# A change to a kernel

A Trainium2 kernel in raw Bass. Each change is traced through the code before it is run; then its result is given, and at the end why.

## The inputs

The reference program's inputs, by name, type and shape:

~~~text
L0_attn_x: float32 [1, 1024, 256]
L0_attn_wq: float32 [256, 256]
L0_attn_wk: float32 [256, 256]
L0_attn_wv: float32 [256, 256]
L0_attn_wo: float32 [256, 256]
L0_ffn_gate_weight: float32 [64, 256]
L0_ffn_w_gate: float32 [64, 256, 96]
L0_ffn_w_up: float32 [64, 256, 96]
L0_ffn_w_down: float32 [64, 96, 256]
~~~

## The kernel

This version passes the check below. Parts that the changes do not touch are left out, as marked.

~~~python
from contextlib import ExitStack
import concourse.bass as bass
from concourse import mybir
F32 = mybir.dt.float32
F32R = mybir.dt.float32r
BF16 = mybir.dt.bfloat16
I32 = mybir.dt.int32
U32 = mybir.dt.uint32
ALU = mybir.AluOpType
ACT = mybir.ActivationFunctionType
AX = mybir.AxisListType
P = 128
N = 1024
D = 256
NT = N // P
DC = D // P
H = 16
DK = D // H
HG = 4
G = H // HG
VW = 32
VC = 20
E = 64
K = 8
I = 96
W_ROW = DC * 2 * I
EXTRA = 32
CAP = P + EXTRA
EG = 4
NG = E // EG
SPARE_AT = E * P
SPILL_AT = E * CAP
SPILL_GROUPS = 16
XROWS = SPILL_AT + SPILL_GROUPS * EG * P
FILLED = SPILL_AT + EG * P
GBUFS = 4
FILL = 8 * P
FILLS = -(-XROWS // FILL)
Y_FILL = 6 * P
Y_FILLS = (XROWS - FILLED) // Y_FILL
MASKED = -1.0e30
TAKEN = -3.0e38
EPS = 1e-5
LN_BATCHES = (0, 2, 5, NT)
BOUNDED = "the table is made of experts clamped to E - 1"
B_BANKS, PV_BANK, A_BANKS = (0, 1, 2), 3, (5, 6, 7)
RING, GU_BANKS, EXTRA_BANK = (0, 1, 2), (5, 3), 7
HALF = N // 2
CT = NT // 2
AHEAD = HG * 12
FIRST_STEPS = 6
OUT_START = 12
NEG_LAG = 2
STAGE_DMAS = 5
SLOTS = 3
BEFORE_EXPERTS = 2
def a_units(i):
    width = (i + 1) * P
    return [(0, width)] if width <= 512 else [(0, 512), (512, width - 512)]
def halves(kt):
    return [(max(kt * P, lo), lo + HALF) for lo in (0, HALF) if kt * P < lo + HALF]
def attention_order():
    stream = []
    for g in range(G):
        tiles = list(reversed(range(NT)))
        if g == 0:
            tiles = tiles[CT:] + tiles[:CT]
        for n, i in enumerate(tiles):
            for j in range(HG):
                stream.append((i + 1, [("max", g, i, j, u) for u in range(len(a_units(i)))]))
                if j == NEG_LAG and n == CT:
                    stream.append((0, [("neg", g, tiles[0] // CT)]))
                if j == NEG_LAG and n == 0 and g > 1:
                    stream.append((0, [("neg", g - 1, 0)]))
        if g in (0, G - 1):
            stream.append((0, [("neg", g, tiles[-1] // CT)]))
    group_work = HG * NT * (NT + 1) // 2
    at, taken = {}, 0
    for g in range(-1, G + 1):
        weight = [step + 1 + (step or (NT if g > 0 else 0)) for step in range(NT)]
        for step in range(NT):
            for j in range(HG):
                here = at[(g, step, j)] = []
                if step == 1 and j == HG - 1 and g >= 1:
                    here += [("post", g - 1, q) for q in range(2)]
                if (g, step, j) == (0, 7, 3):
                    here.append(("table",))
                if g == G - 1 and step * HG + j >= OUT_START:
                    n = step * HG + j - OUT_START
                    here += [("att", n)] if n < NT else []
                    here += [("out", n - 1)] if 1 <= n <= NT else []
                if g < 0:
                    first = HG * CT * (CT + 1) // 2
                    share = first * (j + 1) // HG if step == 0 else \
                        first + (group_work + AHEAD - first) * min(step, FIRST_STEPS) // FIRST_STEPS
                else:
                    share = group_work * (g + 1) + AHEAD + group_work * (
                        sum(weight[:step]) * HG + weight[step] * (j + 1)) // (sum(weight) * HG)
                while stream and (taken < share or stream[0][0] == 0):
                    work, units = stream.pop(0)
                    taken += work
                    here += units
    return at
def ring_order():
    order = [("x", 0, 0), ("x", 0, 1)]
    for n in range(NG + 1):
        for p in range(2):
            order += [("x", n + 1, p)] if n < NG else []
            order += [("y", n, p)]
    return order
def build(nc, x, cos, sin, w_in, w_out, w_gu, w_down, out):
    ctx = ExitStack()
    with ctx:
        def sb(name, shape, dt=F32):
            return ctx.enter_context(nc.sbuf_tensor(name, shape, dt))
        def sem(name):
            return ctx.enter_context(nc.semaphore(name))
        def dram(name, shape, dt=F32):
            return nc.dram_tensor(name, shape, dt).ap()
        WIN = 3 * D + E
        LUMP = 2 * P
        qk_parts = dram("qk_parts", [2 * D, 2, N])
        xd = dram("expert_rows", [XROWS, D])
        yd = dram("expert_results", [XROWS, D])
        x_sb = sb("x_sb", [P, NT, D])
        rows = sb("rows", [P, NT, D])
        w_out_sb = sb("w_out_sb", [P, DC, D])
        ident = sb("ident", [P, P])
        ones = sb("ones", [P, P])
        ident_b = sb("ident_b", [P, P], BF16)
        ones_b = sb("ones_b", [P, P], BF16)
        zero_b = sb("zero_b", [P, P], BF16)
        before_b = sb("before_b", [P, P], BF16)
        mask_kq = sb("mask_kq", [P, P], BF16)
        mask_qk = sb("mask_qk", [P, 512], BF16)
        zero = sb("zero", [P, 512])
        part = sb("part", [P, 1])
        stats = sb("stats", [P, NT, 6])
        moments = sb("moments", [P, NT, 2])
        rstd = sb("rstd", [P, NT])
        var_eps = sb("var_eps", [P, NT])
        minus_half = sb("minus_half", [P, NT])
        v_aug = sb("v_aug", [P, NT, H, VC])
        mx = sb("mx", [P, 2, 2, HG, CT])
        mx_low = sb("mx_low", [P, 2, HG, CT])
        neg_hi = sb("neg_hi", [HG * CT, 2, 2, P], F32R)
        neg_lo = sb("neg_lo", [HG * CT, 2, 2, P], F32R)
        att_raw = sb("att_raw", [P, N])
        rec = sb("rec", [P, 4, HG])
        att = sb("att", [P, NT, D])
        logits = sb("logits", [P, NT, E])
        top_v = sb("top_v", [P, NT, K])
        slot_map = sb("slot_map", [P, NT, E])
        chosen = sb("chosen", [P, NT, E], BF16)
        weight_map = sb("weight_map", [P, NT, E])
        top_s = sb("top_s", [P, NT])
        top_r = sb("top_r", [P, NT])
        slot_f = sb("slot_f", [P, NT, K])
        slot_i = sb("slot_i", [P, NT, K], I32)
        w_raw = sb("w_raw", [P, NT, K])
        w_tok = sb("w_tok", [P, NT, K])
        first_main = sb("first_main", [P, E])
        to_spare = sb("to_spare", [P, E])
        to_spill = sb("to_spill", [P, E])
        cnt = sb("cnt", [P, E])
        n_i = sb("n_i", [P, 2, E], I32)
        n_e = sb("n_e", [P, E])
        t_end = sb("t_end", [P, E])
        t_beg = sb("t_beg", [P, E])
        is_le = sb("is_le", [P, E])
        col = sb("col", [P, 1])
        col_i = sb("col_i", [P, 3], I32)
        col_f = sb("col_f", [P, 2])
        spread = sb("spread", [P, 2, P])
        table_gi = sb("table_gi", [1, 2 * EG * SPILL_GROUPS], I32)
        steps_f = sb("steps_f", [P, 1])
        steps_n = sb("steps_n", [P, 2], I32)
        steps_i = sb("steps_i", [P, 1], I32)
        att_flat = att[:, :, :].rearrange("p t d -> p (t d)")
        map_a = att_flat[:, 0:NT * E].rearrange("p (t e) -> p t e", e=E)
        map_b = att_flat[:, NT * E:2 * NT * E].rearrange("p (t e) -> p t e", e=E)
        rows_flat = rows[:, :, :].rearrange("p t d -> p (t d)")
        attT_first = rows_flat[:, 0:N]
        attT = rows_flat[:, N:2 * N]
        front = ExitStack()
        def front_sb(name, shape, dt=F32):
            return front.enter_context(nc.sbuf_tensor(name, shape, dt))
        cos_sb = front_sb("cos_sb", [P, NT, DK])
        sin_sb = front_sb("sin_sb", [P, NT, DK])
        w_in_sb = front_sb("w_in_sb", [P, DC, WIN])
        xnT = front_sb("xnT", [P, DC, N])
        rope_c = front_sb("rope_c", [P, 2, 2 * D])
        rope_s = front_sb("rope_s", [P, 2, 2 * D])
        qk_rot = front_sb("qk_rot", [P, 2, 2 * D])
        front.close()
        probs = sb("probs", [P, 2, HG, N])
        probs_flat = probs[:, :, :, :].rearrange("p b h n -> p (b h n)")
        g_first = sb("gate_up_first", [P, EG * W_ROW])
        d_first = sb("down_first", [P, EG * D])
        x_first = sb("rows_first", [P, (EG + 1) * D])
        at = [EG * W_ROW, EG * D, (EG + 1) * D]
        wgu = [g_first[:, :], probs_flat[:, 0:at[0]]]
        wdn = [d_first[:, :], probs_flat[:, at[0]:at[0] + at[1]]]
        xe = [x_first[:, :], probs_flat[:, at[0] + at[1]:sum(at)]]
        same = probs_flat[:, sum(at):sum(at) + NT * E].rearrange("p (t e) -> p t e", e=E)
        slot0 = [sb("qz0", [P, 2, HG, HALF], F32R), sb("kz0", [P, 2, HG, HALF], F32R)]
        second = ExitStack()
        slot1 = [second.enter_context(nc.sbuf_tensor(name, [P, 2, HG, HALF], F32R)) for name in ("qz1", "kz1")]
        second.close()
        work = sb("work", [P, 2 * 2 * HG * HALF])
        xT_size, y_size, h_size = EG * DC * CAP, EG * D, 2 * CAP
        xT = [work[:, b * xT_size:(b + 1) * xT_size].rearrange("p (e c n) -> p e c n", e=EG, c=DC) for b in range(2)]
        y_at = 2 * xT_size
        y_sb = [work[:, y_at + b * y_size:y_at + (b + 1) * y_size] for b in range(2)]
        yx_at = y_at + 2 * y_size
        yx_sb = [work[:, yx_at + b * D:yx_at + (b + 1) * D] for b in range(2)]
        h_at = yx_at + 2 * D
        def hidden_part(n):
            return work[0:I, h_at + n * h_size:h_at + (n + 1) * h_size].rearrange("p (e n) -> p e n", e=2)
        th, sg, hh = ([hidden_part(2 * a + p) for p in range(2)] for a in range(3))
        gathered = [work[:, b * K * D:(b + 1) * K * D].rearrange("p (k d) -> p k d", d=D) for b in range(GBUFS)]
        third = ExitStack()
        part_hi = third.enter_context(nc.sbuf_tensor("part_hi", [P, 2, 4, LUMP], F32R))
        part_lo = third.enter_context(nc.sbuf_tensor("part_lo", [P, 2, 4, LUMP], F32R))
        third.close()
        slot2 = [sb("qz2", [P, 2, HG, HALF], F32R), sb("kz2", [P, 2, HG, HALF], F32R)]
        qz = [slot0[0], slot1[0], slot2[0]]
        kz = [slot0[1], slot1[1], slot2[1]]
        ps = ctx.enter_context(nc.psum_tensor("ps", [P, 8, 512], F32))
        s_x = [sem(f"x_loaded{t}") for t in range(NT)]
        s_wqk = sem("qk_weights_loaded")
        s_w = sem("weights_loaded")
        s_rope_tab = sem("rope_tables_loaded")
        s_const = sem("constants_ready")
        s_pchain = sem("pool_chain")
        s_vchain = sem("vector_chain")
        s_zero = sem("zeros_ready")
        s_ones = sem("ones_ready")
        s_clear = [sem(f"spare_rows_set{b}") for b in range(SLOTS)]
        s_filled = sem("expert_rows_zeroed")
        s_yfilled = sem("spill_results_zeroed")
        s_var = sem("variances_ready")
        s_rstd = sem("rstd_ready")
        s_ident = sem("identity_ready")
        s_xn = sem("rows_normalised")
        s_xT = sem("rows_transposed")
        s_xTe = sem("xnT_ready")
        s_proj = sem("qk_projected")
        s_projv = sem("v_projected")
        s_vlog = sem("v_and_logits_out")
        s_rope = sem("rope_products")
        s_rot = sem("qk_rotated")
        s_qkT = sem("qk_transposed")
        s_hi = sem("hi_ready")
        s_lo = sem("lo_ready")
        s_parts = [sem(f"parts_stored{b}") for b in range(2)]
# ... lines 257 to 307 left out
        CONSTS = 11
        CLEARS = (4, 4, 2)
        a_at = attention_order()
        a_order = [unit for units in a_at.values() for unit in units]
        a_no = {unit: n for n, unit in enumerate(a_order)}
        a_before = sum(len(units) for (g, _, _), units in a_at.items() if g < BEFORE_EXPERTS)
        neg_order = [unit[1:] for unit in a_order if unit[0] == "neg"]
        negs_before = sum(unit[0] == "neg" for unit in a_order[:a_before])
        ring = ring_order()
        ring_no = {turn: n for n, turn in enumerate(ring)}
        def a_bank(unit):
            return ps[:, A_BANKS[a_no[unit] % len(A_BANKS)], :]
# ... lines 320 to 322 left out
        def b_no(g, kt, j, lo=None):
            return b_numbers[(g, kt, j, halves(kt)[-1][0] if lo is None else lo)]
        def head_rows(tile, g, j, tile_no, rows_):
            c, t = divmod(tile_no, CT)
            return tile[g % SLOTS][0:rows_, c, j, t * P:(t + 1) * P]
        def ring_bank(kind, n, p):
            turn = ring_no[(kind, n, p)] if n <= NG else 2 * (kind == "y") + p
            return ps[:, RING[turn % len(RING)], :]
        def wait_ring(eng, kind, n, p):
            turn = ring_no[(kind, n, p)] - len(RING)
            if turn >= 0:
                was, m, q = ring[turn]
                eng.wait_ge(s_Xe[q], m + 1) if was == "x" else eng.wait_ge(s_ye, 2 * m + q + 1)
        def gate_up_banks(p):
            return ps[0:I, GU_BANKS[p]:GU_BANKS[p] + 2, :]
        def token_half(tile, c, row=64):
            return tile[row:P, c, :, :].rearrange("p h n -> p (h n)")
        def loop_groups(eng, more, body):
            with eng.Fori(1, SPILL_GROUPS) as s:
                with eng.If(s <= more):
                    body(s)
        def load_more(eng):
            return eng.value_load(steps_i[0:1, 0:1], min_val=0, max_val=SPILL_GROUPS - 1)
        block = ctx.enter_context(nc.Block())
        @block.sync
        def _(sp):
# ... lines 349 to 356 left out
            def store_parts(m):
                for w, (tile, ready) in enumerate(((part_hi, s_hi), (part_lo, s_lo))):
                    sp.wait_ge(ready, 2 * m + 2)
                    sp.dma_start(qk_parts[:, w, :].rearrange("(b p) n -> p b n", p=P)[:, :, m * LUMP:(m + 1) * LUMP],
                                 tile[:, m % 2, :, :].bitcast(F32)).then_inc(s_parts[m % 2], 16)
# ... lines 362 to 374 left out
            def place_negmax(g, c):
                sp.wait_ge(s_neg, neg_order.index((g, c)) + 1)
                for r, src in ((96, neg_hi), (97, neg_lo)):
                    sp.dma_start(qz[g % SLOTS][r:r + 1, c, :, :].bitcast(F32).rearrange("o h (i q) -> o (h i) q", q=P),
                                 src[:, g % 2, c, :].bitcast(F32)).then_inc(s_negd[g % SLOTS][c], 16)
# ... lines 380 to 390 left out
            def load_gate_up(n):
                sp.dma_start(wgu[n % 2], w_gu[n].rearrange("p e w -> p (e w)")).then_inc(s_wg[n % 2], 16)
            def load_down(n):
                sp.dma_start(wdn[n % 2][0:I, :], w_down[n].rearrange("i e d -> i (e d)")).then_inc(s_wd[n % 2], 16)
            def main_rows(tensor, first):
                return tensor[first:first + EG * P, :].rearrange("(e p) d -> p e d", p=P)
            def load_rows(n):
                b = n % 2
                sp.dma_start(xe[b][:, 0:EG * D].rearrange("p (e d) -> p e d", d=D),
                             main_rows(xd, n * EG * P)).then_inc(s_xm[b], 16)
                sp.dma_start(xe[b][:, EG * D:(EG + 1) * D],
                             xd[SPARE_AT + n * P:SPARE_AT + (n + 1) * P, :]).then_inc(s_xx[b], 16)
            def stage_last():
                sp.wait_ge(s_bp, b_no(0, 0, HG - 1) + 1)
                stage(3, 1)
                stage(3, 0)
# ... lines 407 to 419 left out
            load_rows(0)
            sp.wait_ge(s_pv, BEFORE_EXPERTS * NT)
            load_rows(1)
            load_gate_up(1)
# ... lines 424 to 437 left out
            def spill_rows(first):
                sp.dma_start(xe[0][:, 0:EG * D].rearrange("p (e d) -> p e d", d=D),
                             xd[bass.ds(first, EG * P), :].rearrange("(e p) d -> p e d", p=P)).then_inc(s_spill, 16)
            def store_pair(n, p, first):
                sp.wait_ge(s_ye, n * 2 + p + 1)
                b = n % 2 if isinstance(n, int) else 0
                sp.dma_start(yd[bass.ds(first, 2 * P), :].rearrange("(e p) d -> p e d", p=P),
                             y_sb[b][:, p * 2 * D:(p + 1) * 2 * D].rearrange("p (e d) -> p e d", d=D),
                             ).then_inc(s_yst[b], 16)
            def store_spare(n):
                sp.wait_ge(s_yxe, n + 1)
                sp.dma_start(yd[SPARE_AT + n * P:SPARE_AT + (n + 1) * P, :], yx_sb[n % 2]).then_inc(s_yxst[n % 2], 16)
# ... lines 450 to 477 left out
            def spill_group(s):
                sp.wait_ge(s_yst[0], s * 32 + 16 * NG)
                spill_weights(s * (2 * EG))
                spill_rows(s * (EG * P) + SPILL_AT)
                for p in range(2):
                    store_pair(s + NG, p, s * (EG * P) + (SPILL_AT + p * 2 * P))
# ... lines 484 to 499 left out
            def link(ins):
                chained[0] += 1
                ins.then_inc(s_pchain, 1)
                pool.wait_ge(s_pchain, chained[0])
# ... lines 504 to 508 left out
            def spare_keys(b, w):
                pool.memset(token_half(kz[b], w, 0).bitcast(F32), 1.0).then_inc(s_clear[b], 1)
            def spare_queries(b, w):
                pool.memset(token_half(qz[b], w, 0).bitcast(F32), 0.0).then_inc(s_clear[b], 1)
# ... lines 513 to 575 left out
        def _(act):
# ... lines 577 to 579 left out
            def zeros(lo, hi, n):
                return zero[lo:hi, :].rearrange("p (a n) -> p a n", a=1).to_broadcast([hi - lo, n, 512])
            def fill(n):
                r = n * FILL
                count = min(FILL, XROWS - r) // (2 * P)
                act.dma_start(xd[r:r + count * 2 * P, :].rearrange("(p a b) d -> p a (b d)", p=P, b=2),
                              zeros(0, P, count)).then_inc(s_filled, 16)
            def fill_results(n):
                r = FILLED + n * Y_FILL
                act.dma_start(yd[r:r + Y_FILL, :].rearrange("(p a b) d -> p a (b d)", p=P, b=2),
                              zeros(0, P, Y_FILL // (2 * P))).then_inc(s_yfilled, 16)
            def spare_queries(b, w):
                act.activation(token_half(qz[b], w).rearrange("p (a n) -> p a n", n=512), zeros(64, P, HG),
                               ACT.Copy).then_inc(s_clear[b], 1)
            spare_queries(0, 0)
            spare_queries(0, 1)
            def xT_out(t):
                act.wait_ge(s_xT, t + 1)
                act.activation(xnT[:, :, t * P:(t + 1) * P],
                               ps[:, t % 2, 0:DC * P].rearrange("p (c n) -> p c n", n=P), ACT.Copy).then_inc(s_xTe, 1)
            def v_out(t):
                act.wait_ge(s_projv, t + 1)
                bank = ps[:, 4 + t % 2, :]
                act.activation(logits[:, t, :], bank[:, D:D + E], ACT.Copy)
                act.activation(v_aug[:, t, :, 0:DK], bank[:, 0:D].rearrange("p (h c) -> p h c", c=DK),
                               ACT.Copy).then_inc(s_vlog, 1)
            def hi_out(t):
                m = t // 2
                act.wait_ge(s_qkT, t + 1)
                if m >= 2:
                    act.wait_ge(s_parts[m % 2], 32 * (m // 2))
                act.activation(part_hi[:, m % 2, :, t % 2 * P:(t % 2 + 1) * P],
                               ps[:, 6 + t % 2, :].rearrange("p (b n) -> p b n", n=P), ACT.Copy).then_inc(s_hi, 1)
# ... lines 613 to 629 left out
            def exps(g, step, j):
                kt = NT - 1 - step
                if step >= 2 or g > 0:
                    act.wait_ge(s_pv, g * NT + step - 1)
                for lo, hi in halves(kt):
                    n = b_no(g, kt, j, lo)
                    act.wait_ge(s_bp, n + 1)
                    act.activation(probs[:, step % 2, j, lo:hi],
                                   ps[:, B_BANKS[n % len(B_BANKS)], lo % HALF:(hi - 1) % HALF + 1],
                                   ACT.Exp, scale=DK ** -0.5).then_inc(s_be, 1)
            def att_out(g):
                act.wait_ge(s_pv, (g + 1) * NT)
                if g >= 1:
                    act.wait_ge(s_ap, a_no[("post", g - 1, 1)] + 1)
                act.activation(att_raw[:, :], ps[:, PV_BANK:PV_BANK + 2, :].rearrange("p a b -> p (a b)"),
                               ACT.Copy).then_inc(s_acc, 1)
            def tanh(n, p, width):
                act.wait_ge(s_gu, n * 2 + p + 1)
                act.activation(th[p][:, :, 0:width], gate_up_banks(p)[:, :, 0:width], ACT.Tanh,
                               scale=0.5).then_inc(s_th, 1)
            def xT_pair(n):
                act.wait_ge(s_X, n * 2 + 1)
                if isinstance(n, int) and n >= 2:
                    act.wait_ge(s_gu, 2 * n - 3)
                act.activation(xT[n % 2 if isinstance(n, int) else 0][:, 0:2, :, 0:P],
                               ring_bank("x", n if isinstance(n, int) else NG + 1, 0)
                               .rearrange("p (e c n) -> p e c n", e=2, c=DC), ACT.Copy).then_inc(s_Xe[0], 1)
            def result(n, p):
                b = n % 2 if isinstance(n, int) else 0
                act.wait_ge(s_dn, n * 2 + p + 1)
                if isinstance(n, int) and n >= 2:
                    act.wait_ge(s_yst[b], 32 * (n // 2))
                act.activation(y_sb[b][:, p * 2 * D:(p + 1) * 2 * D],
                               ring_bank("y", n if isinstance(n, int) else NG + 1, p), ACT.Copy).then_inc(s_ye, 1)
            def spare_result(n):
                act.wait_ge(s_dnx, n + 1)
                if n >= 2:
                    act.wait_ge(s_yxst[n % 2], 16 * (n // 2))
                act.activation(yx_sb[n % 2], ps[:, EXTRA_BANK, D:2 * D], ACT.Copy).then_inc(s_yxe, 1)
# ... lines 669 to 682 left out
                def spill_group(s):
                    xT_pair(s + NG)
                    for p in range(2):
                        tanh(s + NG, p, P)
                    for p in range(2):
                        result(s + NG, p)
                loop_groups(act, more, spill_group)
            for g in range(G):
                if g == BEFORE_EXPERTS:
                    att_out(g - 1)
                    experts()
                for step in range(NT):
# ... lines 695 to 700 left out
                    if g == 0 and step == 0:
                        act.wait_ge(s_d, 1)
                        act.activation(weight_map[:, :, :], weight_map[:, :, :], ACT.Exp).then_inc(s_e, 1)
                    if g > 0 and step == 0 and g != BEFORE_EXPERTS:
                        att_out(g - 1)
            att_out(G - 1)
# ... lines 707 to 710 left out
        def _(pe):
            def x_transpose(t):
                pe.wait_ge(s_xn, t + 1)
                if t >= 2:
                    pe.wait_ge(s_xTe, t - 1)
                for c in range(DC):
                    last = pe.transpose(ps[:, t % 2, c * P:(c + 1) * P], rows[:, t, c * P:(c + 1) * P], ident[:, :])
                last.then_inc(s_xT, 1)
            def project(t):
                pe.wait_ge(s_xTe, t + 1)
                if t >= 2:
                    pe.wait_ge(s_rope, 3 * (t - 1))
                for c in range(DC):
                    last = pe.matmul(ps[:, 2 + t % 2, 0:2 * D], xnT[:, c, t * P:(t + 1) * P],
                                     w_in_sb[:, c, 0:2 * D], start=(c == 0), stop=(c == DC - 1))
                last.then_inc(s_proj, 1)
            def project_v(t):
                if t >= 2:
                    pe.wait_ge(s_vlog, t - 1)
                for c in range(DC):
                    last = pe.matmul(ps[:, 4 + t % 2, 0:WIN - 2 * D], xnT[:, c, t * P:(t + 1) * P],
                                     w_in_sb[:, c, 2 * D:WIN], start=(c == 0), stop=(c == DC - 1))
                last.then_inc(s_projv, 1)
            def qk_transpose(t):
                pe.wait_ge(s_rot, t + 1)
                if t >= 2:
                    pe.wait_ge(s_lo, t - 1)
                for b in range(4):
                    last = pe.transpose(ps[:, 6 + t % 2, b * P:(b + 1) * P], qk_rot[:, t % 2, b * P:(b + 1) * P],
                                        ident[:, :])
                last.then_inc(s_qkT, 1)
# ... lines 742 to 755 left out
            def counts():
                pe.wait_ge(s_chosen, 1)
                for t in range(NT):
                    pe.matmul(ps[:, 3, 0:E], ones_b[:, :], chosen[:, t, :], start=(t == 0), stop=(t == NT - 1))
                for t in range(NT):
                    for s in range(t + 1):
                        last = pe.matmul(ps[:, 4, t * E:(t + 1) * E], before_b[:, :] if s == t else ones_b[:, :],
                                         chosen[:, s, :], start=(s == 0), stop=(s == t))
                last.then_inc(s_cnt, 1)
            counts()
            pe.wait_ge(s_lo, NT)
            def a_free(unit):
                n = a_no[unit]
                if n >= len(A_BANKS):
                    pe.wait_ge(s_ad, n - len(A_BANKS) + 1)
                return a_bank(unit)
            def max_scores(g, i, j, u):
                lo, width = a_units(i)[u]
                if (j, u) == (0, 0):
                    for c in range(1 if g == 0 and i < CT else 2):
                        pe.wait_ge(s_staged[g % SLOTS][c], 16 * STAGE_DMAS * (g // SLOTS + 1))
                    pe.wait_ge(s_clear[g % SLOTS], CLEARS[g % SLOTS])
                bank = a_free(("max", g, i, j, u))
                pe.matmul(bank[:, 0:width], head_rows(qz, g, j, i, 96), kz[g % SLOTS][0:96, lo // HALF, j, 0:width],
                          start=True, stop=True).then_inc(s_ap, 1)
            def neg_transpose(g, c):
                bank = a_free(("neg", g, c))
                if c == 1:
                    pe.wait_ge(s_mx, g + 1)
                else:
                    pe.wait_ge(s_ad, a_no[("max", g, 0, HG - 1, 0)] + 1)
                pe.transpose(bank[0:HG * CT, 0:P], mx[:, g % 2, c, :, :].rearrange("p h i -> p (h i)"),
                             ident[:, :]).then_inc(s_ap, 1)
# ... lines 789 to 820 left out
            def post(g, q):
                bank = a_free(("post", g, q))
                pe.wait_ge(s_acc, g + 1)
                for t in range(4):
                    last = pe.transpose(bank[:, t * P:(t + 1) * P], att_raw[:, (4 * q + t) * P:(4 * q + t + 1) * P],
                                        ident[:, :])
                last.then_inc(s_ap, 1)
            def spread_columns():
                bank = a_free(("table",))
                pe.wait_ge(s_ones, 1)
                pe.wait_ge(s_spread, 1)
                pe.matmul(bank[:, 0:2 * P], ones[:, :], spread[:, :, :].rearrange("p a b -> p (a b)"),
                          start=True, stop=True).then_inc(s_ap, 1)
            def att_transpose(t):
                bank = a_free(("att", t))
                pe.wait_ge(s_att, 4)
                pe.transpose(bank[:, 0:P], att[:, t, 0:P], ident[:, :]).then_inc(s_ap, 1)
            def out_first(t):
                bank = a_free(("out", t))
                pe.wait_ge(s_ad, a_no[("att", t)] + 1)
                pe.matmul(bank[:, 0:D], attT_first[:, t * P:(t + 1) * P], w_out_sb[:, 0, :],
                          start=True, stop=True).then_inc(s_ap, 1)
            def pair_rows(n, p):
                b = n % 2 if isinstance(n, int) else 0
                bank = ring_bank("x", n if isinstance(n, int) else NG + 1, p)
                for e in range(2):
                    for c in range(DC):
                        last = pe.transpose(bank[:, (2 * e + c) * P:(2 * e + c + 1) * P],
                                            xe[b][:, (2 * p + e) * D + c * P:(2 * p + e) * D + (c + 1) * P], ident[:, :])
                last.then_inc(s_X, 1)
            def transpose_pair(n, p):
                if p == 0 and n < NG:
                    pe.wait_ge(s_xm[n % 2], 16 * (n // 2 + 1))
                if p == 0 and n == NG:
                    pe.wait_ge(s_spill, 16 * (2 * EG + 1))
                wait_ring(pe, "x", n, p)
                pair_rows(n, p)
            def transpose_spare(n):
                pe.wait_ge(s_xx[n % 2], 16 * (n // 2 + 1))
                if n >= 2:
                    pe.wait_ge(s_yxe, n - 1)
                for c in range(DC):
                    last = pe.transpose(ps[:, EXTRA_BANK, c * P:(c + 1) * P],
                                        xe[n % 2][:, EG * D + c * P:EG * D + (c + 1) * P], ident[:, :])
                last.then_inc(s_Xx, 1)
# ... lines 866 to 881 left out
            def down(n, p):
                b = n % 2 if isinstance(n, int) else 0
                pe.wait_ge(s_h, n * 2 + p + 1)
                bank = ring_bank("y", n if isinstance(n, int) else NG + 1, p)
                for e in range(2):
                    last = pe.matmul(bank[:, e * D:(e + 1) * D], hh[p][:, e, 0:P],
                                     wdn[b][0:I, (2 * p + e) * D:(2 * p + e + 1) * D], start=True, stop=True)
                last.then_inc(s_dn, 1)
            def spare_down(n):
                pe.wait_ge(s_Xxe, min(n + 2, NG))
                for e in range(EG):
                    last = pe.matmul(ps[EXTRA * e:EXTRA * (e + 1), EXTRA_BANK, D:2 * D], hh[e // 2][:, e % 2, P:CAP],
                                     wdn[n % 2][0:I, e * D:(e + 1) * D], start=True, stop=True, skip_group_check=True)
                last.then_inc(s_dnx, 1)
            def experts():
# ... lines 897 to 899 left out
                transpose_spare(0)
                pe.wait_ge(s_acc, BEFORE_EXPERTS)
                for n in range(NG + 1):
                    width = CAP if n < NG else P
# ... lines 904 to 920 left out
                def spill_group(s):
                    n = s + NG
                    pe.wait_ge(s_spill, s * (16 * (2 * EG + 1)) + 16 * (2 * EG + 1))
                    for p in range(2):
                        pair_rows(n, p)
                    for p in range(2):
                        gate_up(n, p, P)
                    for p in range(2):
                        down(n, p)
# ... lines 930 to 934 left out
            for g in range(-1, G + 1):
                if g == BEFORE_EXPERTS:
                    for half in range(2):
                        pv(g - 1, NT - 1, half)
                    experts()
                for step in range(NT):
# ... lines 941 to 947 left out
                    for j in range(HG):
# ... lines 949 to 952 left out
                        if j % 2 == 1 and 0 <= g < G and step >= 1:
                            pv(g, step - 1, j // 2)
                        if j % 2 == 1 and g >= 1 and g != BEFORE_EXPERTS and step == 0:
                            pv(g - 1, NT - 1, j // 2)
            for q in range(2):
# ... lines 958 to 968 left out
        def _(dve):
            chained = [0]
            def link(ins):
                chained[0] += 1
                ins.then_inc(s_vchain, 1)
                dve.wait_ge(s_vchain, chained[0])
            def measure(t):
                dve.wait_ge(s_x[t], 16)
                link(dve.bn_stats(stats[:, t, :], x_sb[:, t, :]))
                link(dve.bn_aggr(moments[:, t, :], stats[:, t, :]))
                dve.tensor_scalar(var_eps[:, t:t + 1], moments[:, t, 1:2], EPS, None, ALU.add).then_inc(s_var, 1)
            def normalise(t):
                dve.wait_ge(s_rstd, sum(t >= border for border in LN_BATCHES))
                dve.tensor_scalar(rows[:, t, :], x_sb[:, t, :], moments[:, t, 0:1], rstd[:, t:t + 1],
                                  ALU.subtract, ALU.mult).then_inc(s_xn, 1)
# ... lines 984 to 989 left out
                def table(tab):
                    return tab[:, t, :].rearrange("p (a c) -> p a c", a=1).to_broadcast([P, heads, DK])
# ... lines 992 to 996 left out
            def lo_out(t):
                m = t // 2
                dve.wait_ge(s_hi, t + 1)
                if m >= 2:
                    dve.wait_ge(s_parts[m % 2], 32 * (m // 2))
                here = slice(t % 2 * P, (t % 2 + 1) * P)
                dve.tensor_tensor(part_lo[:, m % 2, :, here], ps[:, 6 + t % 2, :].rearrange("p (b n) -> p b n", n=P),
                                  part_hi[:, m % 2, :, here].bitcast(F32), ALU.subtract).then_inc(s_lo, 1)
            def top(t):
                dve.wait_ge(s_vlog, t + 1)
                dve.max(top_v[:, t, :], logits[:, t, :]).then_inc(s_top, 1)
            def replace(t):
                dve.wait_ge(s_top, t + 1)
                dve.match_replace(slot_map[:, t, :], top_v[:, t, :], logits[:, t, :], TAKEN).then_inc(s_rep, 1)
            for t in range(NT):
                measure(t)
                if t == LN_BATCHES[1] - 1:
                    for first in range(t + 1):
                        normalise(first)
            normalise(LN_BATCHES[1])
            dve.wait_ge(s_rope_tab, 32)
            for t in range(NT):
                rotate(t)
                if t + LN_BATCHES[1] + 1 < NT:
                    normalise(t + LN_BATCHES[1] + 1)
                if t >= 1:
                    lo_out(t - 1)
                    top(t - 1)
                if t >= 2:
                    replace(t - 2)
            top(NT - 1)
            replace(NT - 2)
            lo_out(NT - 1)
            replace(NT - 1)
            def by_expert(vector):
                return vector[:, :].rearrange("p (a e) -> p a e", a=1).to_broadcast([P, NT, E])
            dve.wait_ge(s_const, CONSTS)
            dve.wait_ge(s_rep, NT)
            dve.tensor_scalar(chosen[:, :, :], slot_map[:, :, :], TAKEN, None, ALU.is_equal).then_inc(s_chosen, 1)
            dve.tensor_tensor(weight_map[:, :, :], logits[:, :, :], top_v[:, :, 0:1].to_broadcast([P, NT, E]),
                              ALU.subtract).then_inc(s_d, 1)
            def count_and_map():
                dve.wait_ge(s_cnt, 1)
                dve.wait_ge(s_ones, 1)
                counted = ps[:, 4, :].rearrange("p (t e) -> p t e", e=E)
                link(dve.tensor_copy(cnt[:, :], ps[:, 3, 0:E]))
                link(dve.tensor_scalar(n_i[:, 0, :], cnt[:, :], float(CAP), float(P - 1 - CAP), ALU.max, ALU.add))
                link(dve.tensor_scalar(n_i[:, 1, :], n_i[:, 0, :], P.bit_length() - 1, None, ALU.arith_shift_right))
                link(dve.tensor_scalar(n_e[:, :], n_i[:, 1, :], 0.0, None, ALU.max))
                dve.tensor_tensor_scan(t_end[:, :], ones[:, 0:E], n_e[:, :], 0.0, ALU.mult, ALU.add).then_inc(s_vchain, 1)
                dve.tensor_tensor(slot_map[:, :, :], counted, by_expert(first_main), ALU.add).then_inc(s_vchain, 1)
                chained[0] += 2
                link(dve.scalar_tensor_tensor(map_a, counted, float(P), by_expert(to_spare), ALU.is_ge, ALU.mult))
                link(dve.tensor_tensor(t_beg[:, :], t_end[:, :], n_e[:, :], ALU.subtract))
                link(dve.scalar_tensor_tensor(to_spill[:, :], t_beg[:, :], float(P), to_spill[:, :], ALU.mult, ALU.add))
                link(dve.scalar_tensor_tensor(map_b, counted, float(CAP), by_expert(to_spill), ALU.is_ge, ALU.mult))
                dve.sem_inc(s_smap, 1)
                link(dve.tensor_tensor(slot_map[:, :, :], slot_map[:, :, :], map_a, ALU.add))
                link(dve.tensor_tensor(slot_map[:, :, :], slot_map[:, :, :], map_b, ALU.add))
                link(dve.tensor_tensor(slot_map[:, :, :], slot_map[:, :, :], chosen[:, :, :], ALU.mult))
                for t in range(NT):
                    dve.max(slot_f[:, t, :], slot_map[:, t, :]).then_inc(s_slotf, 1)
                    if t >= 1:
                        dve.wait_ge(s_slotf, t)
                        dve.tensor_scalar(slot_i[:, t - 1, :], slot_f[:, t - 1, :], -1.0, None, ALU.add).then_inc(s_sloti, 1)
                dve.wait_ge(s_slotf, NT)
                dve.tensor_scalar(slot_i[:, NT - 1, :], slot_f[:, NT - 1, :], -1.0, None, ALU.add).then_inc(s_sloti, 1)
            count_and_map()
            def weights():
                dve.wait_ge(s_e, 1)
                link(dve.tensor_tensor(weight_map[:, :, :], weight_map[:, :, :], chosen[:, :, :], ALU.mult))
                link(dve.tensor_reduce(top_s[:, :], weight_map[:, :, :], AX.X, ALU.add))
                link(dve.reciprocal(top_r[:, :], top_s[:, :]))
            def weights_of_rank(k):
                link(dve.tensor_tensor(same, slot_map[:, :, :], slot_f[:, :, k:k + 1].to_broadcast([P, NT, E]),
                                       ALU.is_equal))
                link(dve.tensor_tensor(same, same, weight_map[:, :, :], ALU.mult))
                link(dve.tensor_reduce(w_raw[:, :, k:k + 1].rearrange("p t a -> p (t a)"), same, AX.X, ALU.add))
                if k == K - 1:
                    dve.scalar_tensor_tensor(w_tok[:, :, :], w_raw[:, :, :], 0.5,
                                             top_r[:, :].rearrange("p (t a) -> p t a", a=1).to_broadcast([P, NT, K]),
                                             ALU.mult, ALU.mult).then_inc(s_w8, 1)
            def spill_steps():
                link(dve.tensor_scalar(steps_n[:, 0:1], t_end[:, E - 1:E], 1.0, float(EG - 1), ALU.max, ALU.add))
                link(dve.tensor_scalar(steps_n[:, 1:2], steps_n[:, 0:1], EG.bit_length() - 1, None, ALU.arith_shift_right))
                link(dve.tensor_scalar(steps_f[:, :], steps_n[:, 1:2], -1.0, None, ALU.add))
                link(dve.tensor_copy(steps_i[:, :], steps_f[:, :]))
            def spill_experts():
                link(dve.tensor_scalar(is_le[:, :], t_end[:, :], part[:, 0:1], None, ALU.is_le))
                link(dve.tensor_reduce(col[:, 0:1], is_le[:, :], AX.X, ALU.add))
                link(dve.tensor_scalar(col_i[:, 0:1], col[:, 0:1], float(E - 1), None, ALU.min))
                link(dve.tensor_scalar(col_i[:, 1:2], col_i[:, 0:1], EG.bit_length() - 1, None, ALU.arith_shift_right))
                link(dve.tensor_scalar(col_i[:, 2:3], col_i[:, 0:1], EG - 1, None, ALU.bitwise_and))
                link(dve.tensor_copy(col_f[:, :], col_i[:, 1:3]))
                for a in range(2):
                    last = dve.tensor_scalar(spread[:, a, :], ident[:, :], col_f[:, a:a + 1], None, ALU.mult)
                last.then_inc(s_spread, 1)
            def tables():
                dve.wait_ge(s_ap, a_no[("table",)] + 1)
                bank = a_bank(("table",))
                n = EG * SPILL_GROUPS
                dve.tensor_copy(table_gi[0:1, 0::2], bank[0:1, 0:n])
                dve.tensor_copy(table_gi[0:1, 1::2], bank[0:1, P:P + n]).then_inc(s_table, 1)
                dve.wait_ge(s_table, 1)
                dve.sem_inc(s_ad, 1)
            def use_max(g, i, j, u):
                unit = ("max", g, i, j, u)
                lo, width = a_units(i)[u]
                bank = a_bank(unit)[:, 0:width]
                dve.wait_ge(s_ap, a_no[unit] + 1)
                if lo + width == (i + 1) * P:
                    dve.tensor_tensor_reduce(bank, bank, mask_qk[:, HALF - width:HALF], 1.0, TAKEN, ALU.add, ALU.max,
                                             mx[:, g % 2, i // CT, j, i % CT:i % CT + 1]).then_inc(s_ad, 1)
                else:
                    dve.reduce_max(mx_low[:, g % 2, j, i % CT:i % CT + 1], bank, AX.X).then_inc(s_ad, 1)
                if (i, j, u) == (CT, HG - 1, len(a_units(i)) - 1):
                    dve.wait_ge(s_ad, a_no[unit] + 1)
                    dve.tensor_tensor(mx[:, g % 2, 1, :, :], mx[:, g % 2, 1, :, :], mx_low[:, g % 2, :, :],
                                      ALU.max).then_inc(s_mx, 1)
            def use_neg(g, c):
                unit = ("neg", g, c)
                dve.wait_ge(s_ap, a_no[unit] + 1)
                bank = a_bank(unit)[0:HG * CT, 0:P]
                link(dve.tensor_scalar(neg_hi[:, g % 2, c, :], bank, -1.0, None, ALU.mult))
                dve.scalar_tensor_tensor(neg_lo[:, g % 2, c, :], bank, -1.0, neg_hi[:, g % 2, c, :].bitcast(F32),
                                         ALU.mult, ALU.subtract).then_inc(s_neg, 1)
                dve.wait_ge(s_neg, neg_order.index((g, c)) + 1)
                dve.sem_inc(s_ad, 1)
            def use_post(g, q):
                unit = ("post", g, q)
                dve.wait_ge(s_ap, a_no[unit] + 1)
                bank = a_bank(unit).rearrange("p (t h c) -> p t h c", h=HG, c=VW)
                link(dve.reciprocal(rec[:, :, :].rearrange("p t (h a) -> p t h a", a=1), bank[:, :, :, DK:DK + 1]))
                dve.tensor_tensor(
                    att[:, 4 * q:4 * q + 4, g * HG * DK:(g + 1) * HG * DK].rearrange("p t (h c) -> p t h c", c=DK),
                    bank[:, :, :, 0:DK],
                    rec[:, :, :].rearrange("p t (h a) -> p t h a", a=1).to_broadcast([P, 4, HG, DK]),
                    ALU.mult).then_inc(s_att, 1)
                dve.wait_ge(s_att, 2 * g + q + 1)
                dve.sem_inc(s_ad, 1)
            def use_att(t):
                unit = ("att", t)
                if t == 0:
                    dve.wait_ge(s_scat, 16 * NT * K)
                dve.wait_ge(s_ap, a_no[unit] + 1)
                dve.tensor_copy(attT_first[:, t * P:(t + 1) * P], a_bank(unit)[:, 0:P]).then_inc(s_ad, 1)
            def use_out(t):
                unit = ("out", t)
                dve.wait_ge(s_ap, a_no[unit] + 1)
                dve.tensor_tensor(x_sb[:, t, :], a_bank(unit)[:, 0:D], x_sb[:, t, :], ALU.add).then_inc(s_ad, 1)
            def hidden(n, p, width):
                dve.wait_ge(s_th, n * 2 + p + 1)
                if isinstance(n, int) and n >= 1:
                    dve.wait_ge(s_dn, 2 * n + p - 1)
                    if width > P:
                        dve.wait_ge(s_dnx, n)
                bank = gate_up_banks(p)
                dve.scalar_tensor_tensor(sg[p][:, :, 0:width], th[p][:, :, 0:width], 1.0, bank[:, :, 0:width],
                                         ALU.add, ALU.mult).then_inc(s_sg, 1)
                dve.wait_ge(s_sg, n * 2 + p + 1)
                dve.tensor_tensor(hh[p][:, :, 0:width], sg[p][:, :, 0:width], bank[:, :, CAP:CAP + width],
                                  ALU.mult).then_inc(s_h, 1)
            def xT_pair(n):
                b = n % 2 if isinstance(n, int) else 0
                dve.wait_ge(s_X, n * 2 + 2)
                if isinstance(n, int) and n >= 2:
                    dve.wait_ge(s_gu, 2 * n - 2)
                dve.tensor_copy(xT[b][:, 2:4, :, 0:P], ring_bank("x", n if isinstance(n, int) else NG + 1, 1)
                                .rearrange("p (e c n) -> p e c n", e=2, c=DC)).then_inc(s_Xe[1], 1)
            def xT_spare(n):
                dve.wait_ge(s_Xx, n + 1)
                if n >= 2:
                    dve.wait_ge(s_gu, 2 * n - 2)
                dve.tensor_copy(xT[n % 2][:, :, :, P:CAP].rearrange("p e c n -> p c e n"),
                                ps[:, EXTRA_BANK, 0:D].rearrange("p (c e n) -> p c e n", c=DC, e=EG)).then_inc(s_Xxe, 1)
            def experts():
                xT_pair(0)
                xT_spare(0)
                for n in range(NG + 1):
                    width = CAP if n < NG else P
                    hidden(n, 0, width)
                    hidden(n, 1, width)
                    if n + 1 < NG:
                        xT_spare(n + 1)
                    if n < NG:
                        xT_pair(n + 1)
                    if 2 <= n < 2 + K:
                        weights_of_rank(n - 2)
                dve.wait_ge(s_table, 1)
                more = load_more(dve)
                def spill_group(s):
                    xT_pair(s + NG)
                    for p in range(2):
                        hidden(s + NG, p, P)
                loop_groups(dve, more, spill_group)
            combined = [0]
            def combine(t):
                dve.wait_ge(s_g[t % GBUFS], 16 * K * (t // GBUFS + 1))
                if t == 0:
                    dve.wait_ge(s_w8, 1)
                for k in range(K):
                    last = dve.scalar_tensor_tensor(x_sb[:, t, :], gathered[t % GBUFS][:, k, :], w_tok[:, t, k:k + 1],
                                                    x_sb[:, t, :], ALU.mult, ALU.add)
                    if k < K - 1:
                        link(last)
                last.then_inc(s_comb, 1)
                combined[0] += 1
                dve.wait_ge(s_comb, combined[0])
            spill_at = {3: spill_steps, 5: spill_experts}
            combine_at = {(2, 4): 0, (2, 6): 1, (3, 0): 2, (3, 2): 3}
            use = {"att": use_att, "out": use_out, "table": tables, "max": use_max, "neg": use_neg, "post": use_post}
            for g in range(-1, G + 1):
                if g == BEFORE_EXPERTS:
                    experts()
                for step in range(NT):
                    for j in range(HG):
                        for kind, *what in a_at[(g, step, j)]:
                            use[kind](*what)
                    if g == 0 and step == 1:
                        weights()
                    if g == 0 and step in spill_at:
                        spill_at[step]()
                    if (g, step) in combine_at:
                        combine(combine_at[(g, step)])
            dve.wait_ge(s_ad, len(a_order))
            for m in range(NT // 2):
                dve.wait_ge(s_op, m + 1)
                two = x_sb[:, 2 * m:2 * m + 2, :].rearrange("p t d -> p (t d)")
                dve.tensor_tensor(two, ps[:, 2 + m, :], two, ALU.add).then_inc(s_res, 1)
            dve.wait_ge(s_res, NT // 2)
            for t in range(len(combine_at), NT):
                combine(t)
def kernel(**inputs):
    import numpy as np
    import concourse.bacc as bacc
    from concourse.bass_utils import run_bass_kernel_spmd
    f32 = np.float32
    inv = (f32(10000.0) ** (-(np.arange(0, DK, 2, dtype=f32) / f32(DK)))).astype(f32)
    ang = (np.arange(N, dtype=f32)[:, None] * inv).astype(f32)
    cos = np.repeat(np.cos(ang), 2, axis=1).astype(f32)
    sin = np.repeat(np.sin(ang), 2, axis=1).astype(f32) * np.tile(np.array([-1, 1], f32), DK // 2)
    def by_tile(a):
        return np.ascontiguousarray(a.reshape(NT, P, DK).transpose(1, 0, 2))
    a = {k: np.asarray(v) for k, v in inputs.items()}
    w_in = np.concatenate([a["L0_attn_wq"].T, a["L0_attn_wk"].T, a["L0_attn_wv"].T, a["L0_ffn_gate_weight"].T], 1)
    gu = np.concatenate([a["L0_ffn_w_gate"], a["L0_ffn_w_up"]], 2)
    gu = gu.reshape(NG, EG, DC, P, 2 * I).transpose(0, 3, 1, 2, 4).reshape(NG, P, EG, DC * 2 * I)
    down = a["L0_ffn_w_down"].reshape(NG, EG, I, D).transpose(0, 2, 1, 3)
    arrays = {
        "x": a["L0_attn_x"].reshape(N, D), "cos": by_tile(cos), "sin": by_tile(sin), "w_in": w_in,
        "w_out": a["L0_attn_wo"].T, "w_gu": gu, "w_down": down,
    }
    arrays = {k: np.ascontiguousarray(v) for k, v in arrays.items()}
    nc = bacc.Bacc("TRN2", target_bir_lowering=False, num_devices=1)
    args = [nc.dram_tensor(k, v.shape, mybir.dt.from_np(v.dtype), kind="ExternalInput").ap() for k, v in arrays.items()]
    out = nc.dram_tensor("out", (N, D), F32, kind="ExternalOutput").ap()
    build(nc, *args, out)
    r = run_bass_kernel_spmd(nc, [arrays], core_ids=[0])
    return r.results[0]["out"].reshape(1, N, D)
~~~

## The check

Each version is built for the chip and then run in the instruction-level simulator with its race detector on. The run must end, and the outputs must be finite and agree with the reference within bounds. A version can fail by a data race, a semaphore race, a deadlock, NaN or inf, wrong values, a read of memory that it has not written, or a refusal by the build. The simulator fills memory that was never written with NaN and refuses most reads of bytes that still belong to an earlier tile.

## Change 1, to the kernel above

~~~diff
--- before.py
+++ after.py
@@ -53,7 +53,7 @@
 NEG_LAG = 2
 STAGE_DMAS = 5
 SLOTS = 3
-BEFORE_EXPERTS = 2
+BEFORE_EXPERTS = 3
 def a_units(i):
     width = (i + 1) * P
     return [(0, width)] if width <= 512 else [(0, 512), (512, width - 512)]
@@ -1203,7 +1203,7 @@
                 combined[0] += 1
                 dve.wait_ge(s_comb, combined[0])
             spill_at = {3: spill_steps, 5: spill_experts}
-            combine_at = {(2, 4): 0, (2, 6): 1, (3, 0): 2, (3, 2): 3}
+            combine_at = {}
             use = {"att": use_att, "out": use_out, "table": tables, "max": use_max, "neg": use_neg, "post": use_post}
             for g in range(-1, G + 1):
                 if g == BEFORE_EXPERTS:
~~~

### Trace

1. Hunk 1: `BEFORE_EXPERTS` 2→3. It moves the expert block on every engine from before group 2 to before group 3. It alters `a_before`, `negs_before`, the sync wait `sp.wait_ge(s_pv, BEFORE_EXPERTS * NT)` (16→24), the PE wait on `s_acc` (2→3), and which `pv`/`att_out` calls precede `experts()`. It affects probs (aliased by `wgu[1]`, `wdn[1]`, `xe[1]`, `same`), `work` (over slot 1) and banks 0-7. Hunk 2: `combine_at = {}`. The final loop becomes `range(0, NT)`; it touches `x_sb`, `gathered`, `s_g` and `s_comb`.

2. Does any group still need slot 1 once experts fill `work`? `work` holds 2·2·4·512 = 8192 floats, the size of qz1 plus kz1. Slots are g % 3, so slot 1 serves only g=1; g=3 uses slot 0. Group 1's scores precede group 2's on PE, and `xT_pair(0)` waits on `s_X` from the later expert transposes. Group 3's operands lie outside `work`.

3. Counts on `s_pv`/`s_acc`. PE at g=3 issues `pv(2, 7, half)` for both halves, then `experts()`; the ordinary step-0 call is skipped by `g != BEFORE_EXPERTS`. At g=2 that ordinary call now runs `pv(1, 7, ...)`. ACT: `att_out(0)` at g=1, `att_out(1)` at g=2, `att_out(2)` just before its experts, so `s_acc` = 3, matching PE. `att_out(2)` waits `s_pv` 24 and post(1,1), which runs at (2,1,3). No wait asks for a later event.

4. Can odd expert data overwrite live probs? `load_rows(1)` and `load_gate_up(1)` follow `s_pv` ≥ 24, after pv(2,7), the last read of group 2's probs. ACT's next probs writes, `exps(3,0,·)`, come after its experts, whose `result` calls wait `s_dn` through n=15. `same` is last used at n=9, and later `s_Xe`→`s_gu`→ACT order it before those writes. Ordered both ways.

5. Does the prefetch now need something SP has not issued? One group's work is 4·36 = 144. Originally g<2 ended at 3·144+48: six group-3 units of 8. They start with max(3,7,0), waiting both `s_staged[0][c]`, and include neg(2,0). So `neg_order` = (0,0),(0,1),(1,1),(1,0),(2,1),(2,0),(3,1),(3,0), and `negs_before` goes 6→8.

6. Would placing neg(3,·) before experts deadlock on `stage_last()`? The call site is left out. The old prefix already had place (2,0), whose `s_neg` needs max(3,7,2), hence stage(3). Since that version passes, staging precedes index 5 if the places go in order over the prefix, and index 6 follows it. The printed definitions give no cycle.

7. Bank handover. After experts the first A units are post(2,q) at (3,1,3), not maxima. Its `s_acc` ≥ 3 was met earlier, so could it strike bank 7 while `spare_result(15)` reads? Before it PE issues the step-1 `pv(3,0,·)`, which consumes probs written by ACT's `exps(3,0,·)`, behind `spare_result` on ACT; the line holding pv's wait is left out. Banks 5,6 and 3,4 are last read by `hidden`, and PE's `down` waits `s_h`. `att` and `out` remain at g=3, beyond the block.

8. Combines. Keeping (2,4) would have waited for gathers before experts; the empty dict removes that. `range(len(combine_at), NT)` is 0..7. For t=0: `s_g[0]` ≥ 128, and `s_w8`, set at rank 7 (n=9). For t=4: `s_g[0]` ≥ 256; buffer 0 is released by `s_comb` 1 from t=0, so four buffers rotate without needing t=4 first. For t=7: `s_g[3]` ≥ 256. `combined` runs 1..8.

9. Does removing the early combines lose ordering on `x_sb`? `use_out(t)` and the residual add write it. The DVE pauses on `s_ad` = all units and `s_res` = 4 before combine(0); chained `link` covers k, and `s_comb` the end. Addition order changes only rounding.

10. Prerequisites of experts (`weights`, `spill_steps`, `spill_experts`, table at (0,7,3)) all sit at g=0, still earlier. `use_att(0)` overwrites rows only after `s_scat`.

11. No fault emerges. The riskiest new access is odd expert data over probs, closed by `sp.wait_ge(s_pv, BEFORE_EXPERTS * NT)`. The residual risk is the unprinted sync and Pool code. Forecast: the version passes.

Verdict before the run: it passes the check (chance of passing: 84 in 100).

### Result

The version passed the check.

## Why change 1 passed

A near version read memory that it had not written, or went out of bounds:

~~~text
RuntimeError: Attempt to read data for sbuf tensor kz1 (id: 74) accessed memory that's potentially conflicting with
  - work (line 115, 
~~~

From that version to this one:

~~~diff
--- before.py
+++ after.py
@@ -54,5 +54,5 @@
 STAGE_DMAS = 5
 SLOTS = 3
-BEFORE_EXPERTS = 1
+BEFORE_EXPERTS = 3
 def a_units(i):
     width = (i + 1) * P
@@ -1204,5 +1204,5 @@
                 dve.wait_ge(s_comb, combined[0])
             spill_at = {3: spill_steps, 5: spill_experts}
-            combine_at = {(2, 0): 0, (2, 2): 1, (2, 4): 2, (2, 6): 3, (3, 1): 4, (3, 3): 5}
+            combine_at = {}
             use = {"att": use_att, "out": use_out, "table": tables, "max": use_max, "neg": use_neg, "post": use_post}
             for g in range(-1, G + 1):
~~~

The weak place is `work`. It is allocated after `second.close()`, over the bytes of `qz1` and `kz1`: 2·2·4·512 = 8192 floats against 2·4096. Experts write `xT`, `y_sb` and the hidden tiles there, and the gathers follow, so slot 1 must be dead first.

`kz[g % SLOTS]` with `SLOTS = 3` and `G = 4` gives slot 1 to group 1 alone; group 3 returns to slot 0. With `BEFORE_EXPERTS = 3` the branch `if g == BEFORE_EXPERTS` lets PE pass g=1 and g=2 before `experts()`. `xT_pair(0)` writes `work` only after `act.wait_ge(s_X, n * 2 + 1)`, an increment from PE transposes issued after group 1's matmuls, and PE matmuls complete in program order.

The near version had `BEFORE_EXPERTS = 1`, so experts filled `work` before group 1's attention. Its message names a read of `kz1` against `work`. Group 1's maxima are already issued by the end of g=0 (share 336, against 288 for two groups), so the reader is likely the group 1 score matmul, whose lines are left out. The rule comes from the code's overlapping allocations and from the message. At 2 the kernel was protected in the same way.

The trace in hindsight. The forecast was right. Step 2 decided it: "`work` holds 2·2·4·512 = 8192 floats", slot 1 serves only g=1, and the write waits on `s_X`.

Step 5 is false in "six group-3 units of 8". The old share at the end of g=1 is 480; from 432 the stream takes four entries of 8 (464), then three of 7 (471, 478, 485). That is seven entries, fourteen max units. Its `neg_order` and the 6→8 recount correctly.

Step 6 rested on the left-out place where staging and placing are called, and step 7 on the left-out wait in `pv`. The pass settles both doubts for the simulator only; the chip was not run.

To carry over. When a phase boundary is moved past buffers that share bytes, list which loop index last uses the overlapped slot (here `g % SLOTS`) and check that the new boundary still lies after that use.
